# A change to a kernel

A Trainium2 kernel in Tile. Each change is traced through the code before it is run; then its result is given, and at the end why.

## The inputs

The reference program's inputs, by name, type and shape:

~~~text
x: float32 [2708, 512]
adj: float32 [2708, 2708]
L0_gnn_W: float32 [4, 128, 128]
L0_gnn_V: float32 [4, 2, 128, 1]
L0_gnn_enc_bn_gamma: float32 [512]
L0_gnn_enc_bn_beta: float32 [512]
L0_gnn_enc_mlp_W: float32 [512, 512]
L0_gnn_enc_mlp_b: float32 [512]
L0_gnn_enc_mlp_bn_gamma: float32 [512]
L0_gnn_enc_mlp_bn_beta: float32 [512]
L0_gnn_dec_mlp_W: float32 [512, 512]
L0_gnn_dec_mlp_b: float32 [512]
L0_gnn_dec_mlp_bn_gamma: float32 [512]
L0_gnn_dec_mlp_bn_beta: float32 [512]
L1_gnn_W: float32 [512, 512]
L1_gnn_b: float32 [512]
L2_gnn_weight: float32 [512, 512]
L2_gnn_bias: float32 [512]
L2_gnn_node_w: float32 [512, 1]
L2_gnn_edge_w: float32 [512, 512]
L3_gnn_Wq: float32 [512, 512]
L3_gnn_bq: float32 [512]
L3_gnn_Wk: float32 [512, 512]
L3_gnn_bk: float32 [512]
L3_gnn_Wv: float32 [512, 512]
L3_gnn_bv: float32 [512]
~~~

## The kernel

This version passes the check below. Parts that the changes do not touch are left out, as marked.

~~~python
from contextlib import ExitStack
import concourse.bass as bass
import concourse.tile as tile
from concourse import bass_isa, mybir
from concourse._compat import with_exitstack
from concourse.masks import make_identity
F32 = mybir.dt.float32
F32R = mybir.dt.float32r
BF16 = mybir.dt.bfloat16
U8 = mybir.dt.uint8
AF = mybir.ActivationFunctionType
ALU = mybir.AluOpType
AX = mybir.AxisListType
PSUM = bass.MemoryType.PSUM
P = 128
BN_EPS = 1e-6
LN_EPS = 1e-5
NEG_BIG = -9000000000000000.0
TINY = 1e-30
(G_ENC, B_ENC, MB_ENC, MG_ENC, MBETA_ENC, MB_DEC, MG_DEC, MBETA_DEC, Q_B, K_B) = range(10)
NPRM = 10
@with_exitstack
# ... lines 23 to 47 left out
):
    nc = tc.nc
    N, F = x.shape
    H = w0.shape[1]
    C = F // P
    NT = (N + P - 1) // P
    NFULL = N // P
    BLOCKS = [(i * P, min(P, N - i * P)) for i in range(NT)]
    BANK = 512
    const = ctx.enter_context(tc.tile_pool(name="const", bufs=1))
    big = ctx.enter_context(tc.tile_pool(name="big", bufs=1))
    small = ctx.enter_context(tc.tile_pool(name="small", bufs=4))
    ident = const.tile([P, P], F32, name="ident")
    make_identity(nc, ident)
    prm_sb = const.tile([P, NPRM, C], F32, name="prm_sb")
    nc.sync.dma_start(prm_sb, prm)
    rdeg = const.tile([P, NT], F32, name="rdeg")
    def rows_tile(name):
        return big.tile([P, NT, F], F32, tag="rows", name=name)
    def load_weight(pool, w, name):
        t = pool.tile([P, C, F], F32, tag=name, name=name)
        nc.sync.dma_start(t, w.rearrange("(c p) o -> p c o", p=P))
        return t
    def load_row(pool, v, name):
        t = pool.tile([P, F], F32, tag=name, name=name)
        nc.sync.dma_start(t, v.partition_broadcast(P))
        return t
    def inv_std(dst, var, eps):
        nc.vector.tensor_scalar(dst, var, eps, None, ALU.add)
        nc.scalar.activation(dst, dst, AF.Sqrt)
        nc.vector.reciprocal(dst, dst)
    def layer_norm(dst, y, n):
        st = small.tile([P, 6], F32, tag="ln_st", name="ln_st")
        nc.vector.bn_stats(st[:n], y)
        mv = small.tile([P, 2], F32, tag="ln_mv", name="ln_mv")
        nc.vector.bn_aggr(mv[:n], st[:n])
        rstd = small.tile([P, 1], F32, tag="ln_rstd", name="ln_rstd")
        inv_std(rstd[:n], mv[:n, 1:2], LN_EPS)
        nc.vector.tensor_scalar(dst, y, mv[:n, 0:1], rstd[:n], ALU.subtract, ALU.mult)
    def project_rows(ps, xt, w, n):
        for c in range(C):
            nc.tensor.matmul(ps[:n], xt[:, c, :n], w[:, c, :], start=(c == 0), stop=(c == C - 1))
    NHALF, HB, HP = 2, 3, 2
    HW = 2 * ((N + 3) // 4)
    assert HW <= HB * BANK and NT * P - N < P
    HSPAN = [(k * HW, min(HW, N - k * HW)) for k in range(NHALF)]
    BW = 2 * ((HW + 2 * HB - 1) // (2 * HB))
    HCH = [[(q * BW, min(BW, w - q * BW)) for q in range(HB)] for _, w in HSPAN]
    CHUNKS = [(h0 + q0, w) for (h0, _), ch in zip(HSPAN, HCH) for q0, w in ch]
    NCH = len(CHUNKS)
    SQ = 4
    SW = 2 * ((HW + 2 * SQ - 1) // (2 * SQ))
    SCH = [[(q * SW, min(SW, w - q * SW)) for q in range(SQ)] for _, w in HSPAN]
    BIG, GUARD = 1.0e30, 1.0 + 2.0**-21
    ALONE = 6
    KEPT = [(5, 13, 21), (3, 9, 15, 21)]
    zeros = const.tile([P, NT, NHALF], F32, name="zeros")
    nc.vector.memset(zeros, 0.0)
    dram = ctx.enter_context(tc.tile_pool(name="dram", bufs=1, space=bass.MemoryType.DRAM))
    adj_d = dram.tile([N, N], F32, name="adj_d")
    feats = ExitStack()
    pf = feats.enter_context(tc.tile_pool(name="feat", bufs=1))
    with ExitStack() as l0:
        p0 = l0.enter_context(tc.tile_pool(name="l0", bufs=1))
        kept_d = {
            (hf, p, jt): dram.tile([P, HP, HW], F32, name=f"kept_{hf}_{p}_{jt}")
# ... lines 114 to 118 left out
        f1_d = dram.tile([H, N], F32, name="f1_d")
        SR = SQ * SW // 17
        assert SR <= P and SR * 17 == SQ * SW
        sum_d = dram.tile([H, NHALF, SQ, SW], F32, name="sum_d")
        rs_d = dram.tile([H, NHALF, SQ, SW], F32, name="rs_d")
        def feat_tile(name):
            return pf.tile([P, C, N], F32, tag="feat", name=name)
        ones32 = p0.tile([P, 32], F32, name="ones32")
        nc.vector.memset(ones32, 1.0)
        f2h = p0.tile([P, NT, H], F32, name="f2h")
        bm1 = p0.tile([P, C], F32, name="bm1")
        nc.vector.tensor_scalar(bm1, prm_sb[:, MB_DEC, :], 1.0, None, ALU.subtract)
        w0T_sb = p0.tile([P, H, P], F32, name="w0T_sb")
# ... lines 132 to 134 left out
        def load_mlp(w, name):
            t = p0.tile([P, C, F], F32, tag="mlp_w", name=name)
            nc.sync.dma_start(t, w.rearrange("(c p) o -> p c o", p=P))
            return t
        def project(att, psum):
            held = p0.tile([P, C, F], F32, tag="mlp_w", name="held").rearrange("p c f -> p (c f)")
            w0x = held[:, : H * (P + 2)].rearrange("p (h e) -> p h e", h=H)
            nc.sync.dma_start(w0x[:, :, :P], w0)
            v12 = att.tile([P, H, 2], F32, tag="v12", name="v12", bufs=1)
# ... lines 144 to 147 left out
            pv = psum.tile([P, H, 2], F32, tag="psm0", name="pv")
# ... lines 149 to 155 left out
            f1b = att.tile([P, HP, HW], F32, tag="f1b", name="f1b")
            for k in range(HP):
                for q, (q0, w) in enumerate(HCH[0]):
                    pf = psum.tile([P, HP, BANK], F32, tag=f"po{q}", name="pf")[:, k, :]
# ... lines 160 to 164 left out
            for ci, (c0, w) in enumerate(CHUNKS):
                pf = psum.tile([P, BANK], F32, tag=f"psm{ci % 2}", name="pf")
# ... lines 167 to 174 left out
                f1c = att.tile([P, BW], F32, tag="rs", name="f1c")
                nc.vector.tensor_copy(f1c[:, :w], pf[:, :w])
                nc.gpsimd.dma_start(f1_d[:, c0 : c0 + w], f1c[0 : 32 * H : 32, :w])
            for jt, (j0, n) in enumerate(BLOCKS):
                pxw = psum.tile([P, H // HP, BANK], F32, tag=f"po{jt % HB}", name="pxw")
# ... lines 180 to 201 left out
        def spread_sums(att, hf, p):
            w = HSPAN[hf][1]
            t = att.tile([P, HP, HW], F32, tag="rb", name="rb", bufs=1)
# ... lines 205 to 216 left out
        def attention_pass(values, first, att, psum, finish, f1b=None):
            def count(hf, jt, att, a=None):
                h0, w = HSPAN[hf]
                j0, n = BLOCKS[jt]
                if a is None:
                    a = att.tile([P, HW], F32, tag="a", name="a", bufs=3)
                    nc.sync.dma_start(a[:n, :w], adj_d[j0 : j0 + n, h0 : h0 + w])
                z = att.tile([P, HW], U8, tag="z", name="z", bufs=1)
# ... lines 225 to 233 left out
            def form(hf, p, jt, att, prepare, f1b, tv):
                h0, w = HSPAN[hf]
                j0, n = BLOCKS[jt]
                a = att.tile([P, HW], F32, tag="a", name="a", bufs=4 if first else 3)
                src = adjT if prepare else adj_d
                nc.sync.dma_start(a[:n, :w], src[j0 : j0 + n, h0 : h0 + w])
                if prepare:
                    z = att.tile([P, HW], F32, tag="z", name="z", bufs=1)
# ... lines 242 to 260 left out
            for hf, (h0, w) in enumerate(HSPAN):
                for p in range(H // HP):
                    prepare = first and p == 0
                    if f1b is None or not prepare or hf > 0:
                        f1b = att.tile([P, HP, HW], F32, tag="f1b", name="f1b", bufs=2)
# ... lines 266 to 270 left out
                    both = [
                        psum.tile([P, HP, BANK], F32, tag=f"po{q}", name="po", bufs=1)
# ... lines 273 to 276 left out
                    if first:
                        sums = [
                            psum.tile([P, BANK], F32, tag=f"psm{k}", name="psm", bufs=1)
# ... lines 280 to 282 left out
                    for jt, (j0, n) in enumerate(BLOCKS):
                        t = att.tile([P, HP, HW], F32, tag="t", name="t", bufs=4)
# ... lines 285 to 326 left out
        def elu(pool, ps, w, bias=None, less=-1.0, dst=None):
            r = pool.tile([P, BW], F32, tag="elu_r", name="elu_r", bufs=4)[:, :w]
            m = pool.tile([P, BW], F32, tag="elu_m", name="elu_m", bufs=2)[:, :w]
            if bias is None:
                nc.scalar.activation(m, ps, AF.Exp)
            else:
                nc.scalar.activation(m, ps, AF.Exp, bias=bias)
            nc.vector.tensor_scalar(r, ps, less, -1.0, ALU.add, ALU.max)
            dst = r if dst is None else dst
            nc.vector.scalar_tensor_tensor(dst, m, 1.0, r, ALU.min, ALU.add)
            return dst
        def stats_tile(name, k):
            return p0.tile([P, C, k, 6], F32, tag=name, name=name)
        def batch_scale(stats, gamma, name):
            mv = pf.tile([P, C, 2], F32, name=f"{name}_mv")
            for c in range(C):
                nc.vector.bn_aggr(mv[:, c, :], stats[:, c].rearrange("p k s -> p (k s)"))
            scale = pf.tile([P, C], F32, name=f"{name}_scale")
            inv_std(scale, mv[:, :, 1], BN_EPS)
            nc.vector.tensor_tensor(scale, scale, prm_sb[:, gamma, :], ALU.mult)
            return scale, mv[:, :, 0]
        def batch_shift(scale, mean, beta, name):
            shift = pf.tile([P, C], F32, name=f"{name}_shift")
            nc.vector.tensor_tensor(shift, mean, scale, ALU.mult)
            nc.vector.tensor_tensor(shift, prm_sb[:, beta, :], shift, ALU.subtract)
            return shift
        def small_product(ps, w, v):
            for o in range(C):
                for c in range(C):
                    nc.tensor.matmul(
                        ps[:, o : o + 1],
                        w[:, c, o * P : (o + 1) * P],
                        v[:, c : c + 1],
                        start=(c == 0),
                        stop=(c == C - 1),
                    )
            return ps
        stats = stats_tile("stats_a", SQ * NHALF)
        bias = p0.tile([P, 2, C], F32, name="enc_bias")
        with (
            tc.tile_pool(name="att_a", bufs=2) as att,
            tc.tile_pool(name="ps_a", bufs=1, space=PSUM) as psum,
        ):
# ... lines 370 to 372 left out
            def keep(hf, p, po, sums):
# ... lines 374 to 376 left out
                elif hf == 0 and p == 1:
                    ps = psum.tile([P, HP, BANK], F32, tag="po0", name="ps_beta")[:, 0, :C]
# ... lines 379 to 387 left out
                sm = [att.tile([P, BW], F32, tag="rs", name="sm") for _ in range(HP)]
                if not final:
# ... lines 390 to 396 left out
                    few = att.tile([SR, HP, 17], F32, tag="few", name="few", bufs=1)
# ... lines 398 to 412 left out
                sel = att.tile([P, HW], F32, tag="a", name="sel", bufs=4)
# ... lines 414 to 418 left out
                for k in range(HP):
# ... lines 420 to 423 left out
                    for r, (q0, qw) in enumerate(SCH[hf]):
                        pb = psum.tile(
# ... lines 426 to 439 left out
        with (
            tc.tile_pool(name="att_c", bufs=1) as att,
            tc.tile_pool(name="ps_c", bufs=1, space=PSUM) as psum,
        ):
# ... lines 444 to 456 left out
            for ci, (c0, w) in enumerate(CHUNKS):
                pss = []
                for o in range(C):
                    if o % HP == 0:
                        slot = (C * ci + o) // HP % HB
                        pair = psum.tile([P, HP, BANK], F32, tag=f"po{slot}", name="ps_mlp")
# ... lines 463 to 472 left out
                    if ci == 0 and o == 0:
                        pm = small_product(
                            psum.tile([P, C], F32, tag="misc", name="ps_mean", bufs=2),
                            enc_w,
                            mean1,
                        )
                        nc.vector.tensor_tensor(bias[:, 0, :], bias[:, 0, :], pm, ALU.subtract)
                        nc.vector.tensor_scalar(
                            bias[:, 1, :], bias[:, 0, :], 1.0, None, ALU.subtract
                        )
                for o in range(C):
                    dst = ft[:, o, c0 : c0 + w]
                    r = elu(
                        att, pss[o][:, :w], w, bias[:, 0, o : o + 1], bias[:, 1, o : o + 1]
                    )
                    nc.vector.scalar_tensor_tensor(
                        dst, dst, scale1[:, o : o + 1], r, ALU.mult, ALU.add
                    )
                    nc.vector.bn_stats(stats[:, o, ci, :], dst)
                while turned < NT and sum(BLOCKS[turned]) <= c0 + w:
                    j0, n = BLOCKS[turned]
                    tp = psum.tile([P, C, P], F32, tag="misc", name="tp_emb", bufs=2)
                    for c in range(C):
                        nc.tensor.transpose(tp[:n, c, :], ft[:, c, j0 : j0 + n], ident)
                    nc.scalar.copy(emb[:n, turned, :], tp[:n].rearrange("p c d -> p (c d)"))
                    turned += 1
            scale2, mean2 = batch_scale(stats, MG_ENC, "bn2")
# ... lines 500 to 504 left out
            def decode(hf, p, po, rb):
                h0, w = HSPAN[hf]
                if p == 0:
                    linked = att.tile([P, HW], BF16, tag="linked", name="linked")
# ... lines 509 to 514 left out
                for k in range(HP):
                    h = HP * p + k
                    for q, (q0, qw) in enumerate(HCH[hf]):
                        nc.vector.scalar_tensor_tensor(
                            t[:, h, q0 : q0 + qw],
                            po[HB * k + q][:, :qw],
                            scale2[:, h : h + 1],
                            rb[:, k, q0 : q0 + qw],
                            ALU.mult,
                            ALU.mult,
                        )
                for k in range(HP):
                    h = HP * p + k
                    for q, (q0, qw) in enumerate(HCH[hf]):
                        y = t[:, h, q0 : q0 + qw]
                        nc.vector.scalar_tensor_tensor(
                            y, y, shift2[:, h : h + 1], linked[:, q0 : q0 + qw], ALU.add, ALU.mult
                        )
                        ps = psum.tile([P, BANK], F32, tag="misc", name="ps_y", bufs=2)
                        nc.tensor.matmul(
                            ps[:, :qw], w0T_sb[:, h, :], y, start=True, stop=True
                        )
                        elu(att, ps[:, :qw], qw, dst=y)
                if p + 1 < H // HP:
                    return
                for q, (q0, qw) in enumerate(HCH[hf]):
                    rs = []
                    for o in range(C):
                        ps = psum.tile([P, BANK], F32, tag="misc", name="ps_dec", bufs=2)
                        for c in range(C):
                            nc.tensor.matmul(
                                ps[:, :qw],
                                dec_w[:, c, o * P : (o + 1) * P],
# ... lines 548 to 560 left out
                    for o in range(C):
                        dst = t[:, o, q0 : q0 + qw]
                        nc.vector.tensor_tensor(dst, dst, rs[o], ALU.add)
                        nc.vector.bn_stats(stats[:, o, HB * hf + q, :], dst)
            attention_pass(emb, False, att, psum, decode)
        dsum = small.tile([P, NT], F32, tag="dsum", name="dsum")
        nc.vector.tensor_reduce(dsum, zeros, AX.X, ALU.add)
        nc.vector.tensor_scalar(dsum, dsum, -1.0, float(N), ALU.mult, ALU.add)
        nc.vector.reciprocal(rdeg, dsum)
        xs = rows_tile("xs")
        for it, (i0, n) in enumerate(BLOCKS):
            nc.sync.dma_start(xs[:n, it, :], x[i0 : i0 + n, :])
        scale3, mean3 = batch_scale(stats, MG_DEC, "bn3")
        shift3 = batch_shift(scale3, mean3, MBETA_DEC, "bn3")
    with (
        tc.tile_pool(name="l1", bufs=1) as p1,
        tc.tile_pool(name="l1ps", bufs=2, space=PSUM) as psum,
    ):
        hid_hi = p1.tile([P, NT, F], F32R, name="hid_hi")
        hid_lo = p1.tile([P, NT, F], F32R, name="hid_lo")
# ... lines 581 to 583 left out
        with tc.tile_pool(name="l1a", bufs=1) as pre:
# ... lines 585 to 587 left out
            for c0, w in CHUNKS:
                for c in range(C):
                    cols = ot[:, c, c0 : c0 + w]
                    by, plus = scale3[:, c : c + 1], shift3[:, c : c + 1]
                    if c % 2:
                        nc.scalar.activation(cols, cols, AF.Identity, bias=plus, scale=by)
                    else:
                        nc.vector.tensor_scalar(cols, cols, by, plus, ALU.mult, ALU.add)
                while turned < NT and sum(BLOCKS[turned]) <= c0 + w:
                    it = turned
                    i0, n = BLOCKS[it]
                    xr = xs[:n, it, :]
                    tp = psum.tile([P, C, P], F32, tag="po0", name="tp_out")
                    for c in range(C):
                        nc.tensor.transpose(tp[:n, c, :], ot[:, c, i0 : i0 + n], ident)
                    nc.vector.tensor_tensor(
                        xr, tp[:n].rearrange("p c d -> p (c d)"), xr, ALU.add
                    )
                    layer_norm(xr, xr, n)
                    tp = psum.tile([P, C, P], F32, tag="tp", name="tp")
                    for c in range(C):
                        nc.tensor.transpose(
                            tp[:, c, :n], xs[:n, it, c * P : (c + 1) * P], ident[:n, :n]
                        )
                    xt = pre.tile([P, C, P], F32, tag="xt", name="xt", bufs=2)
                    nc.scalar.copy(xt[:, :, :n], tp[:, :, :n])
                    ps = psum.tile([P, F], F32, tag="po1", name="ps_hid")
                    project_rows(ps, xt, w1_sb, n)
                    full = pre.tile([P, F], F32, tag="full", name="full", bufs=2)
                    nc.vector.tensor_tensor(full[:n], ps[:n], b1_sb[:n], ALU.add)
                    nc.vector.tensor_copy(hid_hi[:n, it, :], full[:n])
                    nc.vector.tensor_tensor(
                        hid_lo[:n, it, :],
                        full[:n],
                        hid_hi[:n, it, :].bitcast(F32),
                        ALU.subtract,
                    )
                    turned += 1
        with tc.tile_pool(name="l1w", bufs=2) as work:
            G = 4
            for g in range(0, NT, G):
                group = range(g, min(g + G, NT))
                c0 = g * P
                w = min(N, c0 + G * P) - c0
                pos = {
                    it: psum.tile([P, F], F32, tag=f"po{it - g}", name="ps_nb", bufs=1 + (it - g < 2))
                    for it in group
                }
                for jt, (j0, m) in enumerate(BLOCKS):
                    raw = work.tile([P, G * P], F32, tag="raw", name="raw", bufs=5)
                    a = work.tile([P, G * P], F32R, tag="at", name="at", bufs=3)
                    if m < P or w < len(group) * P:
                        nc.vector.memset(raw[:, : len(group) * P], 0.0)
                    nc.sync.dma_start(raw[:m, :w], adjT[j0 : j0 + m, c0 : c0 + w])
                    nc.vector.tensor_scalar(
                        a[:, : len(group) * P], raw[:, : len(group) * P], 0.0, None, ALU.not_equal
                    )
                    for it in group:
                        at = a[:, (it - g) * P : (it - g + 1) * P]
                        for k, half in enumerate((hid_hi, hid_lo)):
                            nc.tensor.matmul(
                                pos[it],
                                at,
                                half[:, jt, :],
                                start=(jt == 0 and k == 0),
                                stop=(jt == NT - 1 and k == 1),
                            )
                for it in group:
                    n = BLOCKS[it][1]
                    y = work.tile([P, F], F32, tag="y", name="y1")
                    nc.vector.scalar_tensor_tensor(
                        y[:n], pos[it][:n], rdeg[:n, it : it + 1], xs[:n, it, :], ALU.mult, ALU.add
                    )
                    layer_norm(xs[:n, it, :], y[:n], n)
    feats.close()
    featp = ctx.enter_context(tc.tile_pool(name="featp", bufs=1))
    lonely = NT % 3 == 1
    GROUPS = [list(range(g, min(g + 3, NT))) for g in range(0, NT - lonely, 3)]
    if lonely:
        GROUPS[-1].append(NT - 1)
    GSPAN = [(g[0] * P, sum(BLOCKS[it][1] for it in g)) for g in GROUPS]
    GW = max(w for _, w in GSPAN)
    GB = max(len(g) for g in GROUPS)
    ones = const.tile([P, P], F32, name="ones")
    nc.vector.memset(ones, 1.0)
    def key_tile(name):
        return featp.tile([P, C, N], F32, tag="keys", name=name)
    def transpose_block(psum, dst, it):
        n = BLOCKS[it][1]
        tp = psum.tile([P, C, P], F32, tag="tp", name="tp")
        for c in range(C):
            nc.tensor.transpose(
                tp[:, c, :n], xs[:n, it, c * P : (c + 1) * P], ident[:n, :n]
            )
        nc.vector.tensor_copy(dst, tp[:, :, :n])
    def project_wide(psum, w, xt, width, put):
        for o in range(C):
            ps = psum.tile([P, BANK], F32, tag="tp", name="ps_wide")
            for c in range(C):
                nc.tensor.matmul(
                    ps[:, :width],
                    w[:, c, o * P : (o + 1) * P],
                    xt(c),
                    start=(c == 0),
                    stop=(c == C - 1),
                )
            put(o, ps[:, :width])
    def softmax_layer(keys, values, query, score, weigh, finish, after=None):
        AHEAD = 3
        with (
            tc.tile_pool(name="att", bufs=2) as att,
            tc.tile_pool(name="att_ps", bufs=2, space=PSUM) as psum,
        ):
            def load_a(gi, jt):
                c0, w = GSPAN[gi]
                j0, m = BLOCKS[jt]
                a = att.tile([P, GW], F32, tag="a", name="a_cols", bufs=5)
                nc.sync.dma_start(a[:m, :w], adjT[j0 : j0 + m, c0 : c0 + w])
                return a
            def one_score(st, jt):
                c0, w = GSPAN[st["gi"]]
                j0, m = BLOCKS[jt]
                a = load_a(st["gi"], jt)
                ps = psum.tile([P, BANK], F32, tag="ps_s", name="ps_s")
                for c in range(C):
                    nc.tensor.matmul(
                        ps[:m, :w],
                        keys[:, c, j0 : j0 + m],
                        st["q"][:, c, :],
                        start=(c == 0),
                        stop=(c == C - 1),
                    )
                e = att.tile([P, GW], F32, tag="e", name="e", bufs=NT + AHEAD + 2)
                score(att, e[:m, :w], ps[:m, :w], a[:m, :w], m, w)
                st["e"].append(e)
                if jt == 1:
                    st["mx"] = att.tile([P, GW], F32, tag="mx", name="mx")
                    nc.vector.tensor_tensor(
                        st["mx"][:, :w], st["e"][0][:, :w], e[:, :w], ALU.max
                    )
                elif jt > 1:
                    mx = st["mx"][:m, :w]
                    nc.vector.tensor_tensor(mx, mx, e[:m, :w], ALU.max)
            def spread_max(st):
                gi = st["gi"]
                c0, w = GSPAN[gi]
                k = len(GROUPS[gi])
                tp = psum.tile([P, C, P], F32, tag="tp", name="tp_mx")
                nm = small.tile([P, GB], F32, tag="nm", name="nm")
                dg = att.tile([P, GB, P], F32, tag="dg", name="dg", bufs=1)
                for b, it in enumerate(GROUPS[gi]):
                    n = BLOCKS[it][1]
                    nc.tensor.transpose(
                        tp[:n, b, :], st["mx"][:, b * P : b * P + n], ident
                    )
                    nc.vector.tensor_reduce(
                        nm[:n, b : b + 1], tp[:n, b, :], AX.X, ALU.max, negate=True
                    )
                    nc.vector.tensor_scalar(
                        dg[:n, b, :n], ident[:n, :n], nm[:n, b : b + 1], None, ALU.mult
                    )
                pb = psum.tile([P, BANK], F32, tag="tp", name="pb")
                full = sum(BLOCKS[it][1] == P for it in GROUPS[gi])
                nc.tensor.matmul(
                    pb[:, : full * P],
                    ones,
                    dg[:, :full, :].rearrange("p b i -> p (b i)"),
                    start=True,
                    stop=True,
                )
                for b in range(full, k):
                    n = BLOCKS[GROUPS[gi][b]][1]
                    nc.tensor.matmul(
                        pb[:, b * P : b * P + n], ones[:n], dg[:n, b, :n], start=True, stop=True
                    )
                st["nmax"] = att.tile([P, GW], F32, tag="nmax", name="nmax")
                nc.scalar.copy(st["nmax"][:, :w], pb[:, :w])
            def one_sum(st, jt):
                gi = st["gi"]
                c0, w = GSPAN[gi]
                j0, m = BLOCKS[jt]
                e = st["e"][jt][:m, :w]
                nc.vector.tensor_tensor(e, e, st["nmax"][:m, :w], ALU.add)
                nc.scalar.activation(e, e, AF.Exp)
                if jt == 0:
                    st["acc"] = att.tile([P, GW], F32, tag="acc", name="acc")
                    nc.vector.tensor_copy(st["acc"][:, :w], e)
                    st["po"] = [
                        psum.tile([P, F], F32, tag=f"po{b}", name="po", bufs=1)
                        for b in range(C if after is not None else len(GROUPS[gi]))
                    ]
                else:
                    acc = st["acc"][:m, :w]
                    nc.vector.tensor_tensor(acc, acc, e, ALU.add)
                if weigh:
                    weigh(e, load_a(gi, jt)[:m, :w])
                if after is not None:
                    for f in range(C):
                        nc.tensor.matmul(
                            st["po"][f][:, :w],
                            values[:m, jt, f * P : (f + 1) * P],
                            e,
                            start=(jt == 0),
                            stop=(jt == NT - 1),
                        )
                    return
                for b, it in enumerate(GROUPS[gi]):
                    n = BLOCKS[it][1]
                    nc.tensor.matmul(
                        st["po"][b][:n],
                        e[:, b * P : b * P + n],
                        values[:m, jt, :],
                        start=(jt == 0),
                        stop=(jt == NT - 1),
                    )
            def end(st):
                gi = st["gi"]
                w = GSPAN[gi][1]
                if after is not None:
                    oT = att.tile([P, C, GW], F32, tag="oT", name="oT", bufs=1)
                    for f in range(C):
                        nc.scalar.copy(oT[:, f, :w], st["po"][f][:, :w])
                pr = psum.tile([P, BANK], F32, tag="tp", name="pr")
                for b, it in enumerate(GROUPS[gi]):
                    n = BLOCKS[it][1]
                    nc.tensor.matmul(
                        pr[:n, b : b + 1],
                        st["acc"][:, b * P : b * P + n],
                        ones[:, 0:1],
                        start=True,
                        stop=True,
                    )
                    rs = small.tile([P, 1], F32, tag="rs", name="rs")
                    nc.vector.reciprocal(rs[:n], pr[:n, b : b + 1])
                    if after is None:
                        finish(it, att, st["po"][b][:n], rs[:n])
                        continue
                    ps = psum.tile([P, F], F32, tag="tp", name="ps_o")
                    for c in range(C):
                        nc.tensor.matmul(
                            ps[:n],
                            oT[:, c, b * P : b * P + n],
                            after[:, c, :],
                            start=(c == 0),
                            stop=(c == C - 1),
                        )
                    finish(it, att, ps[:n], rs[:n])
            def begin(gi):
                return {"gi": gi, "e": [], "q": query(gi, att, psum)}
            now = begin(0)
            for jt in range(NT):
                one_score(now, jt)
            for gi in range(len(GROUPS)):
                last = gi + 1 == len(GROUPS)
                ahead = None if last else begin(gi + 1)
                for k in range(NT + AHEAD):
                    if not last and k < NT:
                        one_score(ahead, k)
                    if k == 0:
                        spread_max(now)
                    if k >= AHEAD:
                        one_sum(now, k - AHEAD)
                end(now)
                now = ahead
    hT = key_tile("hT")
    l2_values = ExitStack()
    store = l2_values.enter_context(tc.tile_pool(name="store", bufs=1))
    sup = store.tile([P, NT, F], F32, name="sup")
    natt = const.tile([P, NT], F32, name="natt")
    nc.vector.memset(natt, -3.0e38)
    with (
        tc.tile_pool(name="l2", bufs=1) as p2,
        tc.tile_pool(name="l2w", bufs=2) as work,
        tc.tile_pool(name="l2ps", bufs=4, space=PSUM) as psum,
    ):
        ew_sb = load_weight(p2, edge_w, "ew_sb")
        w2_sb = load_weight(p2, w2, "w2_sb")
        nw_sb = load_row(p2, node_w, "nw_sb")
        for gi, group in enumerate(GROUPS):
            c0, w = GSPAN[gi]
            xt = work.tile([P, C, GW], F32, tag="xt", name="xt_g")
            for b, it in enumerate(group):
                n = BLOCKS[it][1]
                transpose_block(psum, xt[:, :, b * P : b * P + n], it)
            project_wide(
# ... lines 873 to 875 left out
                w,
                lambda o, ps: nc.scalar.copy(hT[:, o, c0 : c0 + w], ps),
            )
            for b, it in enumerate(group):
                n = BLOCKS[it][1]
                ps = psum.tile([P, F], F32, tag="pr", name="ps_sup")
                for c in range(C):
                    nc.tensor.matmul(
                        ps[:n],
                        xt[:, c, b * P : b * P + n],
# ... lines 886 to 888 left out
                    )
                nc.scalar.copy(sup[:n, it, :], ps[:n])
                xn = work.tile([P, F], F32, tag="xn", name="xn")
                nc.vector.scalar_tensor_tensor(
# ... lines 893 to 895 left out
                    nw_sb[:n],
                    ALU.mult,
                    ALU.mult,
                    accum_out=natt[:n, it : it + 1],
                )
        m1 = small.tile([P, 1], F32, tag="m1", name="m1")
        nc.vector.tensor_reduce(m1, natt, AX.X, ALU.max)
        m2 = small.tile([P, 1], F32, tag="m2", name="m2")
        nc.gpsimd.partition_all_reduce(m2, m1, P, bass_isa.ReduceOp.max)
        nc.vector.tensor_scalar(m2, m2, -1.0, None, ALU.mult)
        s1 = small.tile([P, 1], F32, tag="s1", name="s1")
        nc.scalar.activation(natt, natt, AF.Exp, bias=m2, accum_out=s1)
        s2 = small.tile([P, 1], F32, tag="s2", name="s2")
        nc.gpsimd.partition_all_reduce(s2, s1, P, bass_isa.ReduceOp.add)
        nc.vector.reciprocal(s2, s2)
        nc.vector.tensor_scalar(natt, natt, s2, None, ALU.mult)
    with tc.tile_pool(name="l2c", bufs=1) as p2:
        b2_sb = load_row(p2, b2, "b2_sb")
        def masked(att, e, ps, a, m, w):
            neg = att.tile([P, GW], F32, tag="neg", name="neg")
            nc.vector.tensor_scalar(neg[:m, :w], a, 0.0, NEG_BIG, ALU.is_le, ALU.mult)
            nc.vector.tensor_tensor(e, ps, neg[:m, :w], ALU.add)
        def times_adj(e, a):
            nc.vector.tensor_tensor(e, e, a, ALU.mult)
        def finish2(it, att, po, rs):
            n = BLOCKS[it][1]
            y = att.tile([P, F], F32, tag="y", name="y2")
            nc.gpsimd.tensor_tensor(y[:n], xs[:n, it, :], b2_sb[:n], ALU.add)
            nc.vector.tensor_tensor(rs, rs, natt[:n, it : it + 1], ALU.mult)
            nc.vector.scalar_tensor_tensor(y[:n], po, rs, y[:n], ALU.mult, ALU.add)
            layer_norm(xs[:n, it, :], y[:n], n)
        softmax_layer(
            hT,
            sup,
            lambda gi, att, psum: hT[:, :, GSPAN[gi][0] : GSPAN[gi][0] + GSPAN[gi][1]],
            masked,
            times_adj,
            finish2,
        )
    l2_values.close()
    xT3 = key_tile("xT3")
    with tc.tile_pool(name="l3c", bufs=1) as p3:
        qscale = float(1.0 / F**0.5)
        mqk = p3.tile([P, C, F], F32, name="mqk")
        uq = p3.tile([P, C], F32, name="uq")
        wv_sb = load_weight(p3, wv, "wv_sb")
        bv_sb = load_row(p3, bv, "bv_sb")
        with (
            tc.tile_pool(name="l3", bufs=1) as p3a,
            tc.tile_pool(name="l3ps", bufs=2, space=PSUM) as psum,
        ):
            wts = []
            for w, name in ((wq, "wq"), (wk, "wk")):
                raw = load_weight(p3a, w, f"{name}_sb")
                wt = p3a.tile([P, C, F], F32, name=f"{name}T")
                for o in range(C):
                    tp = psum.tile([P, C, P], F32, tag="tp", name="tp_w")
                    for c in range(C):
                        nc.tensor.transpose(tp[:, c, :], raw[:, c, o * P : (o + 1) * P], ident)
                    nc.scalar.copy(wt[:, o, :], tp.rearrange("p c d -> p (c d)"))
                wts.append(wt)
            wqT, wkT = wts
            for c in range(C):
                ps = psum.tile([P, F], F32, tag="tp", name="ps_m")
                for o in range(C):
                    nc.tensor.matmul(
                        ps,
                        wqT[:, o, c * P : (c + 1) * P],
# ... lines 964 to 966 left out
                    )
                nc.vector.tensor_scalar(mqk[:, c, :], ps, qscale, None, ALU.mult)
            pu = psum.tile([P, F], F32, tag="tp", name="ps_u")
            for c in range(C):
                for o in range(C):
                    nc.tensor.matmul(
                        pu[:, c : c + 1],
                        wkT[:, o, c * P : (c + 1) * P],
# ... lines 975 to 977 left out
                    )
            nc.vector.tensor_scalar(uq, pu[:, :C], qscale, None, ALU.mult)
            for it, (i0, n) in enumerate(BLOCKS):
                transpose_block(psum, xT3[:, :, i0 : i0 + n], it)
        def query(gi, att, psum):
            c0, w = GSPAN[gi]
            q = att.tile([P, C, GW], F32, tag="q", name="q")
            project_wide(
                psum,
                mqk,
                lambda c: xT3[:, c, c0 : c0 + w],
                w,
                lambda o, ps: nc.scalar.activation(
                    q[:, o, :w], ps, AF.Identity, bias=uq[:, o : o + 1]
                ),
            )
            return q[:, :, :w]
        def biased(att, e, ps, a, m, w):
            nc.vector.scalar_tensor_tensor(e, a, 2.0, ps, ALU.mult, ALU.add)
        def finish3(it, att, po, rs):
            i0, n = BLOCKS[it]
            y = att.tile([P, F], F32, tag="y", name="y3")
            nc.gpsimd.tensor_tensor(y[:n], xs[:n, it, :], bv_sb[:n], ALU.add)
            nc.vector.scalar_tensor_tensor(y[:n], po, rs, y[:n], ALU.mult, ALU.add)
            layer_norm(y[:n], y[:n], n)
            nc.gpsimd.dma_start(out[i0 : i0 + n, :], y[:n])
        softmax_layer(xT3, xs, query, biased, None, finish3, after=wv_sb)
def _laid_out(i):
    import numpy as np
    def cols(v):
        return np.asarray(v).reshape(4, 128).T
    prm = [
        "L0_gnn_enc_bn_gamma",
# ... lines 1011 to 1020 left out
    w0, v = np.asarray(i["L0_gnn_W"]), np.asarray(i["L0_gnn_V"])
    return {
        "x": i["x"],
        "xT": np.asarray(i["x"]).T,
# ... lines 1025 to 1044 left out
def kernel(**inputs):
    import numpy as np
    import concourse.bacc as bacc
    from concourse.bass_utils import run_bass_kernel_spmd
    nc = bacc.Bacc("TRN2", target_bir_lowering=False, num_devices=1)
    arrays, args = {}, []
    for name, a in _laid_out(inputs).items():
        a = np.ascontiguousarray(a)
        arrays[f"in_{name}_dram"] = a
        args.append(
            nc.dram_tensor(
                f"in_{name}_dram", a.shape, mybir.dt.from_np(a.dtype), kind="ExternalInput"
            ).ap()
        )
    args.append(
        nc.dram_tensor("out_0_dram", inputs["x"].shape, F32, kind="ExternalOutput").ap()
# ... lines 1061 to 1063 left out
    r = run_bass_kernel_spmd(nc, [arrays], core_ids=[0])
    return r.results[0]["out_0_dram"]
~~~

## The check

Each version is built for the chip and then run in the instruction-level simulator with its race detector on. The run must end, and the outputs must be finite and agree with the reference within bounds. A version can fail by a data race, a semaphore race, a deadlock, NaN or inf, wrong values, a read of memory that it has not written, or a refusal by the build. The simulator fills memory that was never written with NaN and refuses most reads of bytes that still belong to an earlier tile. Tile gives a tile its slot at its first write; tiles of one tag take their slots in the order in which the code first writes them, while other ready work may be reordered; a deadlock over slots is found when the kernel is built. The race detector takes semaphore waits and drains, with what follows from them, as order. Queue order serves between TensorE's matmuls and transposes, except in the row-tile case below; on another engine it does not order a compute instruction's write after an earlier compute instruction's read, whatever the distance. It also counts as data races, when nothing orders them, two engines on one PSUM bank and 32-partition quadrant, reads included; two matmuls from different row tiles of one tiling mode into one bank and quadrant; and two Pool instructions in which different Q7 cores both read or both write the same 16 partitions, the cores being counted from each operand's start partition. A wait on an engine's compute instruction covers its earlier compute instructions. Most reads of SBUF or PSUM bytes last written under another tensor's name are refused, padding included.

## Change 1, to the kernel above

~~~diff
--- before.py
+++ after.py
@@ -661,8 +661,9 @@
                     layer_norm(xs[:n, it, :], y[:n], n)
     feats.close()
     featp = ctx.enter_context(tc.tile_pool(name="featp", bufs=1))
-    lonely = NT % 3 == 1
-    GROUPS = [list(range(g, min(g + 3, NT))) for g in range(0, NT - lonely, 3)]
+    GROUP = 3
+    lonely = NT % GROUP == 1
+    GROUPS = [list(range(g, min(g + GROUP, NT))) for g in range(0, NT - lonely, GROUP)]
     if lonely:
         GROUPS[-1].append(NT - 1)
     GSPAN = [(g[0] * P, sum(BLOCKS[it][1] for it in g)) for g in GROUPS]
@@ -692,8 +693,22 @@
                     stop=(c == C - 1),
                 )
             put(o, ps[:, :width])
-    def softmax_layer(keys, values, query, score, weigh, finish, after=None):
+    def softmax_layer(keys, values, query, score, weigh, finish, after=None, mirror=False):
         AHEAD = 3
+        HOME = {it: gi for gi, group in enumerate(GROUPS) for it in group}
+        def key_order(gi):
+            if not mirror:
+                return list(range(NT))
+            early = [jt for jt in range(NT) if HOME[jt] < gi]
+            late = [jt for jt in range(NT) if HOME[jt] >= gi]
+            place = {jt: (k + 0.5) / len(early) for k, jt in enumerate(early)}
+            place |= {jt: (k + 0.5) / len(late) for k, jt in enumerate(late)}
+            return sorted(place, key=place.get)
+        kept = {
+            (g, gi): dram.tile([GSPAN[gi][1], GSPAN[g][1]], F32, name=f"scores_{g}_{gi}")
+            for gi in range(len(GROUPS) if mirror else 0)
+            for g in range(gi)
+        }
         with (
             tc.tile_pool(name="att", bufs=2) as att,
             tc.tile_pool(name="att_ps", bufs=2, space=PSUM) as psum,
@@ -704,28 +719,56 @@
                 a = att.tile([P, GW], F32, tag="a", name="a_cols", bufs=5)
                 nc.sync.dma_start(a[:m, :w], adjT[j0 : j0 + m, c0 : c0 + w])
                 return a
-            def one_score(st, jt):
-                c0, w = GSPAN[st["gi"]]
+            def load_kept(gi, jt):
+                g = HOME[jt]
+                src = kept[g, gi][:, j_in(jt)]
+                s = att.tile([P, GB, P], F32, tag="sm", name="s_kept", bufs=3)
+                full = sum(BLOCKS[it][1] == P for it in GROUPS[gi])
+                nc.sync.dma_start(
+                    s[:, :full, :], src[: full * P].rearrange("(b p) j -> p b j", p=P)
+                )
+                for b in range(full, len(GROUPS[gi])):
+                    n = BLOCKS[GROUPS[gi][b]][1]
+                    nc.sync.dma_start(s[:n, b, :], src[b * P : b * P + n])
+                return s
+            def j_in(jt):
+                b = jt - GROUPS[HOME[jt]][0]
+                return slice(b * P, b * P + BLOCKS[jt][1])
+            def one_score(st, k):
+                gi, jt = st["gi"], st["order"][k]
+                c0, w = GSPAN[gi]
                 j0, m = BLOCKS[jt]
-                a = load_a(st["gi"], jt)
+                a = load_a(gi, jt)
                 ps = psum.tile([P, BANK], F32, tag="ps_s", name="ps_s")
-                for c in range(C):
-                    nc.tensor.matmul(
-                        ps[:m, :w],
-                        keys[:, c, j0 : j0 + m],
-                        st["q"][:, c, :],
-                        start=(c == 0),
-                        stop=(c == C - 1),
-                    )
+                if mirror and HOME[jt] < gi:
+                    s = load_kept(gi, jt)
+                    for b, it in enumerate(GROUPS[gi]):
+                        n = BLOCKS[it][1]
+                        nc.tensor.transpose(
+                            ps[:, b * P : b * P + n], s[:n, b, :], ident[:n, :n]
+                        )
+                else:
+                    for c in range(C):
+                        nc.tensor.matmul(
+                            ps[:m, :w],
+                            keys[:, c, j0 : j0 + m],
+                            st["q"][:, c, :],
+                            start=(c == 0),
+                            stop=(c == C - 1),
+                        )
+                if mirror and HOME[jt] > gi:
+                    s = att.tile([P, GROUP * P], F32, tag="sraw", name="s_raw", bufs=3)
+                    nc.scalar.copy(s[:m, :w], ps[:m, :w])
+                    nc.gpsimd.dma_start(kept[gi, HOME[jt]][j_in(jt), :], s[:m, :w])
                 e = att.tile([P, GW], F32, tag="e", name="e", bufs=NT + AHEAD + 2)
-                score(att, e[:m, :w], ps[:m, :w], a[:m, :w], m, w)
+                score(e[:m, :w], ps[:m, :w], a[:m, :w])
                 st["e"].append(e)
-                if jt == 1:
-                    st["mx"] = att.tile([P, GW], F32, tag="mx", name="mx")
+                if k == 1:
+                    st["mx"] = att.tile([P, GW], F32, tag="mx", name="mx", bufs=1)
                     nc.vector.tensor_tensor(
                         st["mx"][:, :w], st["e"][0][:, :w], e[:, :w], ALU.max
                     )
-                elif jt > 1:
+                elif k > 1:
                     mx = st["mx"][:m, :w]
                     nc.vector.tensor_tensor(mx, mx, e[:m, :w], ALU.max)
             def spread_max(st):
@@ -760,17 +803,17 @@
                     nc.tensor.matmul(
                         pb[:, b * P : b * P + n], ones[:n], dg[:n, b, :n], start=True, stop=True
                     )
-                st["nmax"] = att.tile([P, GW], F32, tag="nmax", name="nmax")
+                st["nmax"] = att.tile([P, GW], F32, tag="nmax", name="nmax", bufs=1)
                 nc.scalar.copy(st["nmax"][:, :w], pb[:, :w])
-            def one_sum(st, jt):
-                gi = st["gi"]
+            def one_sum(st, k):
+                gi, jt = st["gi"], st["order"][k]
                 c0, w = GSPAN[gi]
                 j0, m = BLOCKS[jt]
-                e = st["e"][jt][:m, :w]
+                e = st["e"][k][:m, :w]
                 nc.vector.tensor_tensor(e, e, st["nmax"][:m, :w], ALU.add)
                 nc.scalar.activation(e, e, AF.Exp)
-                if jt == 0:
-                    st["acc"] = att.tile([P, GW], F32, tag="acc", name="acc")
+                if k == 0:
+                    st["acc"] = att.tile([P, GW], F32, tag="acc", name="acc", bufs=1)
                     nc.vector.tensor_copy(st["acc"][:, :w], e)
                     st["po"] = [
                         psum.tile([P, F], F32, tag=f"po{b}", name="po", bufs=1)
@@ -787,8 +830,8 @@
                             st["po"][f][:, :w],
                             values[:m, jt, f * P : (f + 1) * P],
                             e,
-                            start=(jt == 0),
-                            stop=(jt == NT - 1),
+                            start=(k == 0),
+                            stop=(k == NT - 1),
                         )
                     return
                 for b, it in enumerate(GROUPS[gi]):
@@ -797,8 +840,8 @@
                         st["po"][b][:n],
                         e[:, b * P : b * P + n],
                         values[:m, jt, :],
-                        start=(jt == 0),
-                        stop=(jt == NT - 1),
+                        start=(k == 0),
+                        stop=(k == NT - 1),
                     )
             def end(st):
                 gi = st["gi"]
@@ -833,10 +876,12 @@
                         )
                     finish(it, att, ps[:n], rs[:n])
             def begin(gi):
-                return {"gi": gi, "e": [], "q": query(gi, att, psum)}
+                return {
+                    "gi": gi, "e": [], "q": query(gi, att, psum), "order": key_order(gi)
+                }
             now = begin(0)
-            for jt in range(NT):
-                one_score(now, jt)
+            for k in range(NT):
+                one_score(now, k)
             for gi in range(len(GROUPS)):
                 last = gi + 1 == len(GROUPS)
                 ahead = None if last else begin(gi + 1)
@@ -911,10 +956,11 @@
         nc.vector.tensor_scalar(natt, natt, s2, None, ALU.mult)
     with tc.tile_pool(name="l2c", bufs=1) as p2:
         b2_sb = load_row(p2, b2, "b2_sb")
-        def masked(att, e, ps, a, m, w):
-            neg = att.tile([P, GW], F32, tag="neg", name="neg")
-            nc.vector.tensor_scalar(neg[:m, :w], a, 0.0, NEG_BIG, ALU.is_le, ALU.mult)
-            nc.vector.tensor_tensor(e, ps, neg[:m, :w], ALU.add)
+        neg_big = p2.tile([P, 1], F32, name="neg_big")
+        nc.vector.memset(neg_big, NEG_BIG)
+        def masked(e, ps, a):
+            nc.scalar.activation(a, a, AF.Identity, bias=neg_big[: a.shape[0]], scale=1.0e30)
+            nc.vector.scalar_tensor_tensor(e, a, NEG_BIG, ps, ALU.max, ALU.min)
         def times_adj(e, a):
             nc.vector.tensor_tensor(e, e, a, ALU.mult)
         def finish2(it, att, po, rs):
@@ -931,6 +977,7 @@
             masked,
             times_adj,
             finish2,
+            mirror=True,
         )
     l2_values.close()
     xT3 = key_tile("xT3")
@@ -992,7 +1039,7 @@
                 ),
             )
             return q[:, :, :w]
-        def biased(att, e, ps, a, m, w):
+        def biased(e, ps, a):
             nc.vector.scalar_tensor_tensor(e, a, 2.0, ps, ALU.mult, ALU.add)
         def finish3(it, att, po, rs):
             i0, n = BLOCKS[it]
~~~

### Trace

1. The hunks, in order.
   - `GROUP = 3` replaces literals in `lonely` and `GROUPS`.
   - `softmax_layer` gains `mirror`, `HOME`, `key_order` and the DRAM tiles `kept[g, gi]`.
   - `load_kept` is new (tag `sm`, bufs 3), and so is `j_in`. `one_score` takes `k`, transposes stored scores for earlier groups into the `ps_s` bank, stores raw scores for later groups (tag `sraw`, bufs 3), and `mx` drops to bufs=1.
   - `nmax` and `acc` drop to bufs=1. `one_sum` indexes `e` by `k` and the values by `jt`, and start/stop go by `k`.
   - `begin` adds `order`, and the first score loop runs over `k`.
   - `masked` becomes a ScalarE activation in place on `a` plus a Vector max/min with `NEG_BIG`. Tag `neg` goes.
   - The layer-2 call passes `mirror=True`. `biased` gets the shorter signature.

2. Sizes. `KEPT` names block 21, which fits NT >= 22. `SR * 17 == SQ * SW` with N = 2708 gives HW = 1354, SW = 340, and 1360 = 17*80. N = 2708 is therefore taken: NT = 22, last block 20 rows. F = 512 and C = 4 are taken as the largest case that one bank allows. `lonely` is true. GROUPS is six groups of three plus [18,19,20,21]. Widths are 384 six times, then 404. GW = 404, GB = 4, unchanged by `GROUP`.

3. Are the mirrored scores the right numbers? In layer 2, `query` returns a slice of `hT` and keys are `hT`, so score(j,i) = h_j·h_i is symmetric in value. However, the stored block needs no symmetry assumption beyond this. Group g at jt in group gi writes rows `j_in(jt)` and 384 columns of `kept[g, gi]`, of shape [width(gi), width(g)]. Group gi at jt in g reads columns `j_in(jt)` and all rows, giving s[p,b,j] = score(row b*128+p, key j). The transpose puts it at ps[j, b*128+p], which is the wanted layout. For layer 3, `mirror` is false, `kept` is empty and the query differs, so the matmul branch stays.

4. Are all bytes of `kept` written before they are read? `kept[5,6]` is [404,384]. Group 5 writes rows 0-127, 128-255, 256-383 at jt 18, 19, 20 and rows 384-403 at jt 21 (m = 20). Group 6's scores begin in the iteration where group 5 is `now`; all 22 of group 5's scores were written earlier in the code. Tile records the store-to-load dependency on the DRAM tile and waits on the DMA semaphore, which the Trainium skill's DMA page requires for a DMA that reads an earlier DMA's output.

5. Shapes in `load_kept` for gi = 6: full = 3, `src[:384]` rearranged is [128,3,128] against `s[:, :3, :]`; then b = 3, n = 20, `s[:20, 3, :]` from rows 384-403. For gi = 1, full = 3 and the tail loop is empty. The partition step is in dim 0 only on the SBUF side. The transposes read `s[:n, b, :]`, exactly what was loaded, and write 128 partitions by n columns: 0-127, 128-255, 256-383, 384-403, all inside one 2 KiB bank. An early jt is never 21, so m = 128. `sraw` has 384 columns and is used only when gi < HOME[jt], so w = 384.

6. Can the 20-row block come at k = 0 or 1, leaving `st["e"][0][:, :w]` or `acc` partly unwritten? gi = 0: order 0..21, no division by an empty list since the comprehension is empty. gi = 1: late places start .026, .079, and early starts at .167, so the order starts 3, 4. gi = 6: early .028, .083, then 18 at .125, so the order starts 0, 1; block 21 is at .875, between 15 (.861) and 16 (.917). Block 21 never comes near k = 0 or 1. Each order is a permutation of 22 entries.

7. Accumulation with block 21 mid-group: start is at k = 0, stop at k = 21, and each po tag has its own bank. The K = 20 matmul writes the same output elements as its neighbours. It starts at partition 0 like the K = 128 ones and is not a second row tile of the same mode. `e` index k pairs with `order[k]`, and `values[:m, jt]` and `load_a(gi, jt)` use the same jt. The sum is unaffected.

8. Does ScalarE's `nc.scalar.copy(s[:m, :w], ps[:m, :w])` collide with the Vector read of the same bank? The PSUM page of the Trainium skill counts read against read by two engines as a collision. Both accesses name one `ps` tile, and Tile serialises same-bank accesses by two engines within a tensor. The several transposes and the matmuls are all TensorE, in order, before either.

9. Single-slot tags. `mx`: the last read of the old one is in `spread_max(now)` at k = 0; the new one is first written in `one_score(ahead, 1)`, later in code. `nmax`: last read in `one_sum` at k = 24 of the previous iteration, next write at k = 0 of the following. `acc`: last read in `end`, next write at k = 3 of the following. Every slot wait points backwards, as do the waits of `sm` and `sraw`, whose readers follow in the same `one_score`. For `e`, at trip k the live count is 22-(k-3)+(k+1) = 26 of 27. No cycle appears.

10. `masked` values. a = 0: 0*1e30 - 9e15 = -9e15, max with NEG_BIG gives -9e15, min with ps gives -9e15. The old sum ps - 9e15 has an ulp of 2^30, so it gave the same for ordinary scores. a = 1: about 1e30, min gives ps. Negative a clamps to NEG_BIG. An all-masked column still gives exp(0). 1e30 is finite in fp32. `neg_big[:m]` is [m,1], memset before; the in-place `a` is not reused, since `one_sum` loads again. The Vector instruction has one SBUF and one PSUM tensor input, which is legal.

11. Space in layer 2, 32-byte padding, per partition.
    - const: 512+160+96+192+512+96 = 1568. rows: 45056. small: 384*4 = 1536 over the printed tags. keys: 43328. sup: 45056. l2c: 2048+32 = 2080. Subtotal 138624.
    - att: a 5*1632 = 8160; e 27*1632 = 44064; mx, nmax, acc 4896; dg 2048; y 4096; sm 6144; sraw 4608. Subtotal 74016.
    - Total 212640 against about 208 KiB (224 KiB - 16 KiB = 212992). 352 bytes remain. The old total was 210016. Further `small` tags in left-out lines or builder constants could use the rest; the printed lines fit. Layer 3 only shrinks.

12. PSUM: ps_s 2, tp 2, po0-po3 4, making 8 banks as before. The added Pool work is a DMA issue from SBUF to DRAM, with no cast and no PSUM.

13. Weighing. No fault follows from the printed lines. The riskiest new access is the read of `kept[g, gi][:, j_in(jt)]`, closed by the stores over all rows in `nc.gpsimd.dma_start(kept[gi, HOME[jt]][j_in(jt), :], s[:m, :w])`, earlier in code and tracked by Tile. The remaining doubt is the 352-byte space margin. The forecast is a pass.

Verdict before the run: it passes the check (chance of passing: 84 in 100).

### Result

The version passed the check. It also gave the right result on a Trainium2 chip.

## Why change 1 passed

A near version was refused by the build:

~~~text
ValueError: Not enough space for pool "att" with 79.0625 kb per partition, max_allocated=0 in MemoryType.SB. There was 72.46875 kb per partition left
  Pool allocated at kernel.py:713
  line 1110, in kernel: gnn_stack_kernel(tc, *args)
~~~

From that version to this one:

~~~diff
--- before.py
+++ after.py
@@ -723,5 +723,5 @@
                 g = HOME[jt]
                 src = kept[g, gi][:, j_in(jt)]
-                s = att.tile([P, GB, P], F32, tag="sm", name="s_kept", bufs=4)
+                s = att.tile([P, GB, P], F32, tag="sm", name="s_kept", bufs=3)
                 full = sum(BLOCKS[it][1] == P for it in GROUPS[gi])
                 nc.sync.dma_start(
@@ -765,5 +765,5 @@
                 st["e"].append(e)
                 if k == 1:
-                    st["mx"] = att.tile([P, GW], F32, tag="mx", name="mx")
+                    st["mx"] = att.tile([P, GW], F32, tag="mx", name="mx", bufs=1)
                     nc.vector.tensor_tensor(
                         st["mx"][:, :w], st["e"][0][:, :w], e[:, :w], ALU.max
@@ -804,5 +804,5 @@
                         pb[:, b * P : b * P + n], ones[:n], dg[:n, b, :n], start=True, stop=True
                     )
-                st["nmax"] = att.tile([P, GW], F32, tag="nmax", name="nmax")
+                st["nmax"] = att.tile([P, GW], F32, tag="nmax", name="nmax", bufs=1)
                 nc.scalar.copy(st["nmax"][:, :w], pb[:, :w])
             def one_sum(st, k):
@@ -814,5 +814,5 @@
                 nc.scalar.activation(e, e, AF.Exp)
                 if k == 0:
-                    st["acc"] = att.tile([P, GW], F32, tag="acc", name="acc")
+                    st["acc"] = att.tile([P, GW], F32, tag="acc", name="acc", bufs=1)
                     nc.vector.tensor_copy(st["acc"][:, :w], e)
                     st["po"] = [
@@ -960,5 +960,5 @@
         nc.vector.memset(neg_big, NEG_BIG)
         def masked(e, ps, a):
-            nc.scalar.activation(a, a, AF.Identity, bias=neg_big[: a.shape[0]], scale=1.0e38)
+            nc.scalar.activation(a, a, AF.Identity, bias=neg_big[: a.shape[0]], scale=1.0e30)
             nc.vector.scalar_tensor_tensor(e, a, NEG_BIG, ps, ALU.max, ALU.min)
         def times_adj(e, a):
~~~

The tightest place is SBUF space for `att` in the layer-2 call. `mirror=True` adds two tags: `sm` at 2048 bytes a buffer and `sraw` at 1536. The near version used `bufs=4` for `sm` and the pool default of 2 for `mx`, `nmax` and `acc`, and asked for 79.0625 kb, that is 80960 bytes. The message left 72.46875 kb, 74208 bytes. One `sm` buffer less frees 2048, and one buffer less of each of the three 1632-byte tags frees 4896. 80960 - 6944 = 74016, so 192 bytes remain. The sum matches the message exactly; the rule is the pool limit stated in the message.

The single slots do not deadlock. The old `mx` is last read in `spread_max(now)` at k = 0, before `ahead` first writes its own at k = 1. `nmax` is last read by the final `one_sum`, and `acc` in `end(now)`, before their next writes.

The values hold because `query` in layer 2 returns a slice of `hT`, the same tile as the keys, so the stored score block transposed is the wanted one. `nc.gpsimd.dma_start(kept[gi, HOME[jt]][j_in(jt), :], s[:m, :w])` fills every row, the last 20 included, before `load_kept` reads them in code order; Tile supplies the wait.

The trace in hindsight. The forecast was right. Steps 9 and 11 decided it: backward slot waits, and an `att` sum of 74016 bytes that the near message confirms. Step 11 is false in "352 bytes remain": the message left 74208, so 192 remain. With its subtotal "138624", its own limit of 212992 would leave 74368, 160 more than the message's 74208; the tiles of the printed lines do not account for those 160 bytes. Step 10 is false in "has an ulp of 2^30": 9e15 lies below 2^53, so the ulp is 2^29; its conclusion stands. Step 2 inferred N = 2708 and took F = 512, and the exact match supports both. The result settles the doubt over the space margin.

To carry over. When a change adds tile tags to an SBUF pool that is nearly full, add up every tag times its buffers in bytes, and for each tag cut to one buffer check that the old tile's last read comes before the new tile's first write in code order.
